# A change to a kernel

A Trainium2 kernel in raw Bass. Each change is traced through the code before it is run; then its result is given, and at the end why.

## The inputs

From the reference program:

~~~python
kernel_name = 'mk_adaln_attn_ffn_d2_seqx_r8_f1a274'
~~~

The reference program's inputs, by name, type and shape:

~~~text
x: float32 [4, 256, 256]
fside_BxSxS_0: float32 [4, 256, 256]
cond_512: float32 [4, 64]
L0_cond_w: float32 [256]
L0_cond_u: float32 [256]
L0_attn_Wq: float32 [256, 256]
L0_attn_Wk: float32 [256, 256]
L0_attn_Wv: float32 [256, 256]
L0_attn_Wo: float32 [256, 256]
L0_cond2_w: float32 [256]
L0_cond2_u: float32 [256]
L0_ffn_w1: float32 [1024, 256]
L0_ffn_g1: float32 [256]
L0_ffn_w2: float32 [1024, 256]
L0_ffn_g2: float32 [256]
L0_ffn_w3: float32 [256, 1024]
L0_ffn_g3: float32 [1024]
L1_cond_w: float32 [256]
L1_cond_u: float32 [256]
L1_attn_in_proj_w: float32 [1344, 256]
L1_attn_conv_w: float32 [768, 4]
L1_attn_conv_b: float32 [768]
L1_attn_dt_bias: float32 [64]
L1_attn_A_log: float32 [64]
L1_attn_D: float32 [64]
L1_attn_norm_w: float32 [512]
L1_attn_out_proj_w: float32 [256, 512]
L1_cond2_w: float32 [256]
L1_cond2_u: float32 [256]
L1_ffn_w_gate: float32 [8, 256]
L1_ffn_w1: float32 [8, 704, 256]
L1_ffn_w2: float32 [8, 256, 704]
L1_ffn_w3: float32 [8, 704, 256]
~~~

## The kernel

This version passes the check below. Parts that the changes do not touch are left out, as marked.

~~~python
import concourse.bass as bass
from concourse import mybir
from contextlib import ExitStack
from math import exp
P = 128
B, T, D = 4, 256, 256
N = B * T
CT = D // P
NT = N // P
HALF = 512
NCH = N // HALF
NH, HD = 16, 16
VW = 2 * HD
G4 = NH // 4
H = 1024
HT = H // P
DIN, NS, SH, SP_ = 512, 128, 64, 8
XT = DIN // P
Q = 32
NC = P // Q
HG = SH // 4
PROJ = DIN + DIN + 2 * NS + SH
NE, FF = 8, 704
# ... lines 24 to 40 left out
E30 = exp(30.0)
MAGIC = 1.5 * 2.0 ** 23
def build(nc, a, arow, ypair, out):
    F = mybir.dt.float32
    BF = mybir.dt.bfloat16
# ... lines 46 to 50 left out
    with ExitStack() as ctx:
        def sb(name, shape, dt=F):
            return ctx.enter_context(nc.sbuf_tensor(name, shape, dt))
# ... lines 54 to 57 left out
        arena = sb("arena", [P, ARENA])
        K = 1024
# ... lines 60 to 77 left out
        wu = sb("wu", [P, 4, 2, CT])
        inproj = sb("inproj", [P, CT, PROJ])
        outproj = sb("outproj", [P, XT, D])
# ... lines 81 to 86 left out
        cmask = sb("cmask", [P, NC])
        eps5 = sb("eps5", [P, 1])
        dskip = sb("dskip", [P, XT])
        normw = sb("normw", [P, XT])
        wgate = sb("wgate", [P, CT, NE])
        tf = sb("tf", [P, B])
        hf = sb("hf", [P, B])
        cb = sb("cb", [P, B])
        ew = sb("ewx", [P, 4, CT])
        dec, omd, dq, rdq = (sb(n, [P, 4, CT, B]) for n in ("dec", "omd", "dq", "rdq"))
# ... lines 97 to 104 left out
        magic, half, mhalf = (sb(n, [P, 1]) for n in ("magic", "half", "mhalf"))
        ss3, msq3, root3, rms3, peak3, den3, oscale3, iscale3 = \
# ... lines 107 to 116 stand in the diff
        def by_half(o):
            return arena[:, o * K:(o + 2) * K].rearrange("p (c a n) -> p c a n", c=NCH, a=CT)
# ... lines 119 to 124 left out
        pt_mid = [R[:, 3, c] for c in range(NCH)]
# ... lines 126 to 128 left out
        wo = arena[:, 25 * K + 512:26 * K + 512].rearrange("p (g n) -> p g n", g=4)
        nmx = sb("nmx", [P, 2, 4])
# ... lines 131 to 139 stand in the diff
            return [ffn(o + n * i, n) for i in range(2)]
        sqf = [ffn(c * K).rearrange("p (a n) -> p a n", a=CT) for c in range(2)]
# ... lines 142 to 157 left out
        xbd = [wide(12 * K + 512).rearrange("p h (c q) -> p h c q", c=NC), wide(14 * K + 512).rearrange("p h (c q) -> p h c q", c=NC)]
        es = arena[:, 6 * K:6 * K + 512].rearrange("p (c i h) -> p c i h", c=NC, i=NT)
# ... lines 160 to 165 left out
        xdt, hg, hgT = pair(20 * K + 512, 512), pair(21 * K + 512, 512), pair(22 * K + 512, 512)
        sqT = [arena[:, 23 * K + 512:24 * K], spent[:, 0:512]]
# ... lines 168 to 207 left out
        ub = sb("ub", [P, P], BF)
        oneb = sb("oneb", [P, P], BF)
# ... lines 210 to 213 left out
        oh = dmats[1][:, 384:384 + 2 * NT * NE].rearrange("p (s i e) -> p s i e", s=2, i=NT)
        mb = sb("mb", [P, NT, NE], BF)
        pick = dmats[1][:, 640:640 + 2 * NT * NE].rearrange("p (s i e) -> p s i e", s=2, i=NT)
# ... lines 217 to 235 left out
        PS = ctx.enter_context(nc.psum_tensor("PS", [P, 8, HALF], F))
        PSB = PS[:, :, :].rearrange("p b n -> p (b n)")
        def bank(i, n=HALF):
            return PS[:, i, 0:n]
        ld = {k: sem("ld_" + k) for k in ("x", "f", "f1", "cond", "const", "small", "ffn", "attn", "ssd", "gb", "route")}
# ... lines 241 to 247 left out
        NAMES = """dve_self act_self pool_self pe_sum dve_ones act_cond dve_fmin act_euk dve_fc dve_den act_guess dve_R dve_scan
# ... lines 249 to 252 left out
            pe_yo dve_hg act_opw pe_op pe_lg dve_mask pe_rank dve_tab pe_xtok act_xtok pe_xbt act_xbt act_si dve_hb
            pe_y act_y dve_tokv pe_ids dve_gid dve_out pe_up pe_w act_w dve_xdt dve_xw pe_s act_s act_xbd pe_t
            act_hgt act_rs dve_dec act_decay dve_rinv pe_r act_rT dve_num act_ekq act_ekvq act_sq act_yw
            dve_hqt dve_iden dve_msq dve_peak pe_rows pe_ss pool_made pool_osc pool_root dve_ht pe_ht""".split()
        S = {n: sem(n) for n in NAMES}
        def chained(eng, own):
            count = {}
            def done(ins, name=own):
                count[name] = count.get(name, 0) + 1
                ins.then_inc(S[name], 1)
                eng.wait_ge(S[name], count[name])
            return done
        def rows_of(s, q):
            return ypair[N * s + 2 * P * q:N * s + 2 * P * (q + 1), :].rearrange("(i p) n -> p i n", p=P)
        block = ctx.enter_context(nc.Block())
        @block.sync
        def _(sp):
# ... lines 270 to 277 stand in the diff
            for n, m in (("ident", ident), ("negmask", negmaskf), ("ugt", ugt), ("tri", tri),
                         ("step", step), ("iota", iota)):
                load(m[:], a[n], "const")
            load(wqkv, a["wqkv"], "attn")
            load(wo, a["wo"], "attn")
            load(hmask[:], a["hmask"], "attn")
            for n, m in (("inproj", inproj), ("outproj", outproj), ("convw", convw), ("convb", convb), ("dtb", dtb),
                         ("alog", alog), ("dskip", dskip), ("normw", normw), ("wgate", wgate), ("gtf", gtf), ("lef", lef),
                         ("cmask", cmask)):
                load(m[:], a[n], "ssd")
# ... lines 288 to 295 stand in the diff
                sp.wait_ge(S["act_atok"], c + 1)
                sp.dma_start(arow[512 * c:512 * (c + 1), :].rearrange("(i p) n -> p i n", p=P), rows[:, 4 * c:4 * c + 4, :])\
                    .then_inc(st_row, 16)
            sp.wait_ge(S["pe_op"], NT)
            sp.wait_ge(S["dve_tab"], 1)
            for n in range(FETCHES):
                r = n % RING
                if n >= RING:
                    sp.wait_ge(S["pe_y"], STEP_OF[n - RING] + 1)
                if n == 1:
                    sp.wait_ge(ld_xin[0], 16)
                e = sp.value_load(tab[0:1, n:n + 1], min_val=0, max_val=NE - 1)
                we = a["moe"][bass.ds(e, 1), :, :].rearrange("e p n -> (e p) n")
                sp.dma_start(ring[:, r, 0:CT * UPW], we[:, 0:CT * UPW]).then_inc(ld_ring[r], 16)
                sp.dma_start(ring[:, r, CT * UPW:EW], we[:, CT * UPW:EW]).then_inc(ld_dn[r], 16)
            sp.wait_ge(st_y, 16 * BLK)
            for q in range(4):
                sp.dma_start(y01[:, 0, 2 * q:2 * q + 2, :], rows_of(0, q)).then_inc(ld_y[q], 16)
            for i in range(0, NT, 2):
                sp.wait_ge(S["dve_out"], i // 2 + 1)
                sp.dma_start(out[P * i:P * (i + 2), :].rearrange("(i p) n -> p i n", p=P), xtok[:, i:i + 2, :])\
                    .then_inc(st_out, 16)
            sp.wait_ge(st_out, 16 * NT // 2)
        @block.gpsimd
        def _(pool):
# ... lines 321 to 324 left out
            pool.wait_ge(ld["gb"], 32)
# ... lines 326 to 341 left out
            def weighted(i):
# ... lines 343 to 345 left out
                pool.tensor_tensor(z3[i % 4], hh[i % 2], gb, ALU.mult).then_inc(S["pool_z3"], 1)
# ... lines 347 to 376 left out
            def masked_decay(i, half):
                pool.wait_ge(S["act_seg"], 4 * i + 2 * half + 2)
                pool.wait_ge(S["dve_tok"], i + 1)
# ... lines 380 to 389 stand in the diff
            masked_decay(0, 0)
            masked_decay(0, 1)
# ... lines 392 to 414 left out
        def _(act):
# ... lines 416 to 418 left out
            act.dma_start(wu[:], a["wu"]).then_inc(ld["small"], 16)
            sc.preload_act_table_set(LN_EXP)
            act.wait_ge(S["pe_sum"], 1)
            sc.activation(tf[:], bank(7, B), ACT.Exp, scale=-1.0).then_inc(S["act_cond"], 1)
            act.wait_ge(ld["small"], 16)
            done(sc.activation(ew[:], wu[:, :, 0, :], ACT.Exp))
            sc.activation(ew[:], ew[:], ACT.Exp, scale=-1.0).then_inc(S["act_exw"], 1)
            def decay(i):
# ... lines 427 to 429 left out
                if i >= 2:
                    act.wait_ge(S["dve_scan"], 2 * (i - 1))
                for n in range(4):
                    ct, b = divmod(n, 2)
                    sc.activation(dmats[i % 2][:, n * T:(n + 1) * T], notfirst[:], ACT.Copy,
                                  scale=dec[:, m, ct, 2 * c + b:2 * c + b + 1]).then_inc(S["act_decay"], 1)
            def scaled_inputs(i, w):
                m, c = divmod(i, 2)
                src, dst, name = ((ek, ekq, "act_ekq"), (ekv, ekvq, "act_ekvq"))[w]
                act.wait_ge(S["act_ek"], 2 * c + 1)
                if w:
                    act.wait_ge(S["dve_fc"], min(c, i) + 1)
                if i:
                    act.wait_ge(S["dve_scan"], 2 * i - 1 + w)
                for n in range(4):
                    ct, b = divmod(n, 2)
                    sc.activation(dst[:, n * T:(n + 1) * T], src[:, c, n * T:(n + 1) * T], ACT.Copy,
                                  scale=dq[:, m, ct, 2 * c + b:2 * c + b + 1]).then_inc(S[name], 1)
            def exp_inputs(c):
# ... lines 449 to 455 stand in the diff
            def bonus(i):
                m, c = divmod(i, 2)
                if i:
# ... lines 459 to 465 stand in the diff
                act.wait_ge(S["dve_den"], i + 1)
                done(sc.activation(db, df, ACT.Relu, bias=tiny[:, 0:1]))
                done(sc.activation(db, db, ACT.Ln, bias=tiny[:, 1:2]))
                sc.activation(db, db, ACT.Exp, scale=-1.0).then_inc(S["act_guess"], 1)
# ... lines 470 to 496 left out
            for w in range(3):
                wv = R[:, 1 + w].rearrange("p c n -> p (c n)")
                sc.activation(wv, wv, ACT.Tanh, scale=winv[:, w:w + 1]).then_inc(S["act_tanh"], 1)
            act.wait_ge(ld["attn"], 48)
            def queries(c, mt, b):
                act.wait_ge(S["pe_q"], CT * c + mt + 1)
                for e in range(2):
                    sc.activation(qT[e][:, c, mt, :], bank(b), ACT.Copy, scale=hmask[:, e:e + 1]).then_inc(S["act_q"], 1)
            def pt_copy(u):
# ... lines 506 to 512 left out
                sc.activation(pt(u)[:, 0:n], PSB[:, 4 * HALF:4 * HALF + n], ACT.Copy).then_inc(S["act_pt"], 1)
            def turned_sums(p):
                act.wait_ge(S["pe_r"], p + 1)
                sc.activation(rT[:, p % 2, :], PS[:, 6 + p % 2, 256:512], ACT.Copy).then_inc(S["act_rT"], 1)
# ... lines 517 to 561 left out
            for c in range(2):
                act.wait_ge(S["dve_A"], 3 + c)
                sc.activation(sqf[c], A[:, :, c * HALF:(c + 1) * HALF], ACT.Square).then_inc(S["act_sq"], 1)
            def sigmoid_tiles(g):
                lo, hi = ROUTE[g]
                act.wait_ge(S["dve_x"], X_FFN + hi)
                sc.activation(A[:, :, lo * P:hi * P], xT[:, :, lo * P:hi * P], ACT.Sigmoid).then_inc(S["act_sg"], 1)
            def silu(i):
                act.wait_ge(S["pool_osc"], i // 4 + 1)
                for k in (2 * i, 2 * i + 1):
# ... lines 572 to 574 left out
                    sc.activation(sw[k % 2], bank(2 * (k % 2)), ACT.Silu, scale=oscale[:, i, 0:1]).then_inc(S["act_sw"], 1)
# ... lines 576 to 584 left out
            def out_rows(i):
# ... lines 586 to 589 left out
                sc.activation(otok[i % 2], bank(4, D), ACT.Copy, scale=oscale3[:, i:i + 1])\
# ... lines 591 to 603 left out
                    sigmoid_x(2, 0)
            sigmoid_x(2, 1)
# ... lines 606 to 613 stand in the diff
            done(sc.activation(soft, soft, ACT.Exp, scale=-1.0))
            sc.activation(soft, soft, ACT.Ln, bias=1.0).then_inc(S["act_sp2"], 1)
            def conv_start(n):
                act.wait_ge(S["pe_xbc"], n + 4 if n < 3 else 2 * n + 2)
                k, b = XBC_ORDER[n], XBC_BANK[n]
                done(sc.activation(xc[:, k, :], PSB[:, b * HALF:(b + 2) * HALF], ACT.Identity,
                                   scale=convw[:, k, 3:4], bias=convb[:, k:k + 1]), "act_cv")
            def decay_exp(n):
                act.wait_ge(S["pe_w"], n + 1)
                b = 1 - n % 2
                if n < NC:
                    m = Q * (n + 1)
                    dst, src = ddt[0:m, n].rearrange("p i h -> p (i h)"), PS[0:m, b, :]
                elif n == NC:
                    dst, src = es.rearrange("p c i h -> p (c i h)"), bank(b)
                else:
                    dst, src = est.rearrange("p c i h -> p (c i h)"), bank(b, 256)
                sc.activation(dst, src, ACT.Exp).then_inc(S["act_w"], 1)
# ... lines 632 to 636 left out
            for n in range(NC + 2):
                decay_exp(n)
            for n in range(6):
                if n + 2 < 6:
                    conv_start(n + 2)
                act.wait_ge(S["dve_cv"], n + 1)
                k = XBC_ORDER[n]
# ... lines 644 to 649 stand in the diff
            def decays(i, q):
                act.wait_ge(S["pe_seg"], 2 * i + q // 2 + 1)
                if i >= 2 and q == 0:
                    act.wait_ge(S["pe_yd"], i - 1)
                sc.activation(lm[i % 2][:, 16 * q:16 * q + 16, :].rearrange("p h t -> p (h t)"), bank(q % 2), ACT.Exp)\
                    .then_inc(S["act_seg"], 1)
            def state(i, c):
# ... lines 657 to 659 left out
                sc.activation(sst[:, c - 1, :], bank(4 + (c - 1) % 2), ACT.Copy).then_inc(S["act_s"], 1)
            def by_chunk(i):
# ... lines 662 to 664 left out
                for c in range(NC):
                    last = sc.activation(xbd[i % 2][:, :, c, :], xdt[i % 2].rearrange("p (h q) -> p h q", h=SH), ACT.Copy,
                                         scale=cmask[:, c:c + 1])
                last.then_inc(S["act_xbd"], 1)
            def turned(i):
                act.wait_ge(S["pe_t"], i + 1)
# ... lines 671 to 684 stand in the diff
            for i in range(NT):
                if i + 1 < NT:
# ... lines 687 to 690 left out
                if i >= 2:
                    inverse_root(i - 2)
# ... lines 693 to 701 left out
                if i:
                    turned(i - 1)
# ... lines 704 to 711 stand in the diff
                act.wait_ge(S["pe_at"], c + 5)
                sc.activation(rows[:, 4 * c:4 * c + 4, :], PSB[:, (4 + 2 * c) * HALF:(6 + 2 * c) * HALF].rearrange("p (i n) -> p i n", i=4),
                              ACT.Copy).then_inc(S["act_atok"], 1)
            def token_x(c):
                act.wait_ge(S["pe_xtok"], c + 1)
                sc.activation(xtok[:, 4 * c:4 * c + 4, :], PSB[:, (4 + 2 * c) * HALF:(6 + 2 * c) * HALF].rearrange("p (i n) -> p i n", i=4),
                              ACT.Copy).then_inc(S["act_xtok"], 1)
# ... lines 719 to 725 left out
            sc.activation(wt[:, 1, :], delta[:], ACT.Sigmoid, scale=-1.0).then_inc(S["act_xtok"], 1)
            act.wait_ge(S["dve_tokv"], 1)
            sc.activation(tokv[:].rearrange("p s i h v b -> p (s i h) v b")[:, :, 1, :], here[:].rearrange("p i (h b) -> p (i h) b", h=2),
                          ACT.Copy, scale=pcol[:]).then_inc(S["act_xtok"], 1)
            sc.preload_act_table(ACT.Silu)
            def turned_block(b):
# ... lines 732 to 734 left out
                sc.activation(xbT[b % 2].rearrange("p k n -> p (k n)"), bank(6, 256), ACT.Copy).then_inc(S["act_xbt"], 1)
# ... lines 736 to 752 left out
            def result(b):
# ... lines 754 to 756 left out
                sc.activation(yb[b % YB], bank(7, 256), ACT.Copy).then_inc(S["act_y"], 1)
# ... lines 758 to 768 left out
            for i in range(NT):
                if i % 2 == 0:
                    act.wait_ge(ld_y[i // 2], 32)
                sc.activation(yw[:, i, :], y01[:, 1, i, :], ACT.Copy, scale=wt[:, 1, i:i + 1]).then_inc(S["act_yw"], 1)
        @block.vector
        def _(dve):
# ... lines 775 to 778 left out
            done(v.memset(notfirst[:, 0:1], 0.0), "dve_ones")
            done(v.memset(tiny[:, 0:1], -1e-8))
# ... lines 781 to 787 stand in the diff
            done(v.tensor_scalar(hf[:], tf[:], 0.5, 0.5, ALU.mult, ALU.add))
            done(v.tensor_scalar(cb[:], tf[:], 0.2, 0.8, ALU.mult, ALU.add))
            dve.wait_ge(S["act_exw"], 1)
            done(v.tensor_tensor(dec[:], ew[:].unsqueeze(3).broadcast_to([P, 4, CT, B]),
                                 hf[:].unsqueeze(1).unsqueeze(1).broadcast_to([P, 4, CT, B]), ALU.mult), "dve_dec")
# ... lines 793 to 795 left out
            smallest(0)
            done(v.reciprocal(rdq[:], dq[:]))
# ... lines 798 to 831 stand in the diff
                    done(v.scalar_tensor_tensor(df, df, 1e-8, db, ALU.max, ALU.mult))
                    done(v.scalar_tensor_tensor(df, df, 2.0, db, ALU.subtract, ALU.mult))
                if k == 6:
                    done(v.scalar_tensor_tensor(R[:, m, c, :], nf, -1.0, df, ALU.mult, ALU.mult), "dve_R")
# ... lines 836 to 839 left out
            def ternary_scales():
                dve.wait_ge(S["pe_sum"], 2)
                done(v.tensor_scalar(wsc[:], bank(6, 3), 1.0 / (D * H), None, ALU.mult))
# ... lines 843 to 890 left out
            def maxima(u):
# ... lines 892 to 895 left out
                src = PSB[:, 2 * (u % 2) * HALF:(2 * (u % 2) + 2) * HALF].rearrange("p (j s) -> p j s", j=4)
                done(v.tensor_reduce(nmx[:, u % 2, :], src[:, :, 0:P * (tt + 1)], X, ALU.max, negate=True), "dve_max")
            def gate_part(n):
                i, k = 1 + n // FRAME, n % FRAME
                for part in ((0,), (2,), (3,), (5, 6), ())[k]:
# ... lines 901 to 907 stand in the diff
                    inverse_sums(u // 2 - 1)
                maxima(u)
# ... lines 910 to 913 left out
                for n in PARTS[u]:
# ... lines 915 to 917 left out
                if u in (17, 18):
                    for i in (2 * u - 30, 2 * u - 29):
# ... lines 920 to 929 stand in the diff
                done(v.tensor_tensor(sl, sl, psum, ALU.add), name)
            dve.wait_ge(S["act_atanh"], 1)
            done(v.tensor_scalar(wat[:], wat[:], 0.5 / 127.0, None, ALU.mult))
            dve.wait_ge(ld["gb"], 32)
# ... lines 934 to 951 left out
            def quantised(c):
                cols = slice(c * HALF, (c + 1) * HALF)
# ... lines 954 to 1001 left out
            for s in range(NT + 6):
# ... lines 1003 to 1012 left out
                if 0 <= s - 1 < NT:
# ... lines 1014 to 1020 stand in the diff
            done(v.memset(eps5[:], 1e-5))
# ... lines 1022 to 1027 stand in the diff
            for n in range(6):
                dve.wait_ge(S["act_cv"], n + 1)
                k, b = XBC_ORDER[n], XBC_BANK[n]
                o = xc[:, k, :].rearrange("p (b t) -> p b t", b=B)
                s = PSB[:, b * HALF:(b + 2) * HALF].rearrange("p (b t) -> p b t", b=B)
                for back in (1, 2, 3):
                    done(v.scalar_tensor_tensor(o[:, :, back:], s[:, :, 0:T - back], convw[:, k, 3 - back:4 - back],
# ... lines 1035 to 1040 left out
                                 "dve_dt" if r and c else "dve_self")
                if 1 <= n <= NC:
# ... lines 1043 to 1048 stand in the diff
                return w.rearrange("p (h q) -> p h q", h=SH)
            def weighted(i, chunks):
# ... lines 1051 to 1092 left out
            def add_out(i):
                dve.wait_ge(S["act_rs"], i + 1)
                t2 = t1.rearrange("p (a n) -> p a n", a=CT)
                done(v.tensor_tensor(t2, PS[:, 3, 256:512].rearrange("p (a n) -> p a n", a=CT),
                                     rsb[i % 2].unsqueeze(1).broadcast_to([P, CT, P]), ALU.mult))
                sl = xT[:, :, i * P:(i + 1) * P]
                done(v.tensor_tensor(sl, sl, t2, ALU.add), "dve_x")
            def square_sum(i):
                dve.wait_ge(S["act_hgt"], 2 * i + 2)
                if i >= 2:
                    dve.wait_ge(S["pe_op"], i - 1)
                done(v.tensor_reduce(sq1[i % 2], sqT[i % 2].rearrange("p (l n) -> p n l", l=XT), X, ALU.add), "dve_sq")
# ... lines 1105 to 1110 left out
            for i in range(NT):
                if i:
                    gated(i - 1)
                if i >= 2:
                    square_sum(i - 2)
                if i + 1 < NT:
                    front_x(i + 1)
                if i >= 2:
                    add_out(i - 2)
                if i + 1 < NT:
                    front_b(i + 1)
            def gate_tiles(g):
                lo, hi = ROUTE[g]
                dve.wait_ge(S["act_sg"], 7 + g)
                a_ = A[:, :, lo * P:hi * P]
# ... lines 1126 to 1136 stand in the diff
                done(v.tensor_copy(lg[:, lo:hi, :], PS[:, ROUTE_BANK[g], NE * lo:NE * hi].rearrange("p (i e) -> p i e", e=NE)))
                for i in range(lo, hi):
                    done(v.max(top[:, i, :], lg[:, i, :]))
            def top_two(g):
                lo, hi = ROUTE[g]
                h, b48 = slice(lo, hi), [P, hi - lo, NE]
                for i in range(lo, hi):
                    done(v.max_index(tix[:, i, :], top[:, i, :], lg[:, i, :]))
                done(v.tensor_copy(tixf[:, h, 0:2], tix[:, h, 0:2]))
                for s in range(2):
                    done(v.tensor_tensor(oh[:, s, h, :], iota[:].unsqueeze(1).broadcast_to(b48),
# ... lines 1148 to 1167 stand in the diff
                                         pos[:, s, h].unsqueeze(2).broadcast_to(some), ALU.is_equal))
            def blocks():
                full, odd = fullodd[:, 0, :], fullodd[:, 1, :]
                dve.wait_ge(S["pe_rank"], 3)
                done(v.tensor_scalar(nunit[:], bank(2, NE), 1.0 / UNIT, 31.5 / UNIT, ALU.mult, ALU.add))
                done(v.tensor_scalar(full, bank(2, NE), 1.0 / P, -0.5 / P, ALU.mult, ALU.add))
# ... lines 1174 to 1178 left out
                each = [P, FETCHES, NE]
# ... lines 1180 to 1184 left out
                done(v.tensor_scalar(tab[:], tabu[:], NE - 1, None, ALU.bitwise_and), "dve_tab")
# ... lines 1186 to 1188 left out
            def tokens_of_blocks():
# ... lines 1190 to 1210 left out
                done(v.tensor_scalar(gid[:], oid[:], N - 1, None, ALU.bitwise_and), "dve_gid")
            top_values(0)
            top_two(0)
            add_out(NT - 1)
# ... lines 1215 to 1229 stand in the diff
                h = hb[s % 2]
                if kind == "whole":
# ... lines 1232 to 1238 left out
                elif kind == "two":
# ... lines 1240 to 1275 left out
        def _(pe):
            mm = nc.tensor.matmul
# ... lines 1278 to 1324 left out
            def scores(u):
# ... lines 1326 to 1333 left out
                ct, ch, t = g // 2, i // 4, (i % 4) * P
# ... lines 1335 to 1516 left out
            def gate_in(i):
                if i < 2:
                    pe.wait_ge(S["act_w"], NC + 1 + i)
# ... lines 1520 to 1541 left out
            def tokens_x(i):
                if 1 <= i <= 2:
                    pe.wait_ge(S["dve_xw"], i)
                if i >= 3:
                    pe.wait_ge(S["act_hgt"], 2 * (i - 2))
# ... lines 1547 to 1558 left out
            def segments(i, j):
# ... lines 1560 to 1564 left out
                for r in range(2):
                    rows, cols = slice(64 * r, 64 * r + 64), [slice(64 * c, 64 * c + 64) for c in range(2)]
# ... lines 1567 to 1588 left out
            def within(i):
# ... lines 1590 to 1599 left out
                for h in range(16):
                    for l in range(XT):
                        last = mm(PS[column(l), 6, h * Q:(h + 1) * Q], lm[i % 2][:, 16 * l + h, :],
                                  xbd[i % 2][:, 16 * l + h].rearrange("p c q -> p (c q)"), start=False, stop=(h == 15))
                last.then_inc(S["pe_yd"], 1)
            def between(i):
                pe.wait_ge(S["act_s"], SBEF[i] + 3)
                o = bank(7).rearrange("p (h c q) -> p h c q", h=16, c=NC)
                for c in range(1, NC):
                    for l in range(XT):
                        last = acc(o[column(l), :, c, :], [(xc[:, 5, chunk_of(i, c)], sst[:, c - 1, l * P:(l + 1) * P])])
                if i % 2:
                    o = bank(5).rearrange("p (h c q) -> p h c q", h=16, c=NC)
                    for c in range(NC):
                        for l in range(XT):
                            last = acc(o[column(l), :, c, :], [(xc[:, 5, chunk_of(i, c)], sst[:, NC - 1, l * P:(l + 1) * P])])
                last.then_inc(S["pe_yo"], 1)
            def turn(i):
                pe.wait_ge(S["dve_hg"], i + 1)
                pe.wait_ge(S["dve_xw"], min(i + 3, NT))
                pe.wait_ge(S["act_hgt"], 2 * i)
                for c in range(NC):
# ... lines 1622 to 1628 stand in the diff
                if i == 0:
                    pe.wait_ge(S["act_opw"], XT)
                for mt in range(CT):
                    acc(PS[:, 3, 256 + mt * P:256 + (mt + 1) * P],
                        [(outproj[:, l, mt * P:(mt + 1) * P], hgT[i % 2][:, l * P:(l + 1) * P]) for l in range(XT)])
            def mean_square(i):
                pe.wait_ge(S["dve_sq"], i + 1)
                acc(PS[:, 3, 0:P], [(ones[:], sq1[i % 2])], "pe_op")
# ... lines 1637 to 1641 left out
            for i in range(NT):
# ... lines 1643 to 1646 left out
                if i >= 2:
                    mean_square(i - 2)
# ... lines 1649 to 1661 left out
            def logits(g, tiles):
                pe.wait_ge(S["dve_A"], 7 + g)
                for i in tiles:
                    acc(PS[:, ROUTE_BANK[g], i * NE:(i + 1) * NE], [(A[:, kt, i * P:(i + 1) * P], wgate[:, kt, :]) for kt in range(CT)], "pe_lg")
            def token_rows(c):
                for i in range(4):
                    for ct in range(CT):
                        n = (4 + 2 * c) * HALF + i * D + ct * P
                        last = nc.tensor.transpose(PSB[:, n:n + P], A[:, ct, (4 * c + i) * P:(4 * c + i + 1) * P], ident[:])
                last.then_inc(S["pe_at"], 1)
            def ranks(g):
                pe.wait_ge(S["dve_mask"], g + 1)
                if g == 2:
# ... lines 1675 to 1681 stand in the diff
                pe.wait_ge(S["dve_tokv"], 3)
                for n in range(2 * NT):
                    for h in range(2):
                        last = mm(PS[UNIT * h:UNIT * h + UNIT, 0, 64:64 + 2 * BLK], posoh[:, n // NT, n % NT, :],
                                  tokv[:, n // NT, n % NT, h].rearrange("p v b -> p (v b)"), start=(n == 0), stop=(n == 2 * NT - 1))
                last.then_inc(S["pe_ids"], 1)
            def token_x(c):
                for i in range(4):
                    for ct in range(CT):
# ... lines 1691 to 1710 stand in the diff
            token_x(1)
            block_tokens()
# ... lines 1713 to 1773 left out
            def down_block(s):
# ... lines 1775 to 1789 left out
                else:
                    for f in range(FT):
                        for l in range(2 if kind == "two" else 1):
                            c = f * P + UNIT * l
                            last = mm(PS[UNIT * l:UNIT * l + UNIT, 7, 0:D], h[:, c:c + UNIT], down(FETCH[s] + l)[:, f, :],
# ... lines 1795 to 1808 left out
            down_block(BLK - 1)
XBC_BANK = (2, 4, 6, 2, 4, 6)
# ... lines 1811 to 1818 stand in the diff
ROUTE_BANK = (0, 1, 3)
# ... lines 1820 to 1822 left out
def arrange(x):
    import numpy as np
    f4 = np.float32
    def kt(w):
        return np.ascontiguousarray(w.reshape(-1, P, w.shape[-1]).transpose(1, 0, 2))
    def pv(v):
        return np.ascontiguousarray(v.reshape(-1, P).T)
# ... lines 1830 to 1832 left out
    o["xT"] = kt(x["x"].reshape(N, D).T)
    o["fT"] = kt(x["fside_BxSxS_0"].reshape(N, D).T).reshape(P, CT, NCH, HALF).transpose(0, 2, 1, 3).reshape(P, NCH, -1)
    o["condT"] = np.ascontiguousarray(x["cond_512"].T)
    mods = ("L0_cond", "L0_cond2", "L1_cond", "L1_cond2")
    o["wu"] = np.ascontiguousarray(np.stack([np.stack([pv(x[m + "_w"]), pv(x[m + "_u"])], 1) for m in mods], 1))
# ... lines 1838 to 1860 left out
    both = np.concatenate([w1[..., :full], w3[..., :full], w1[..., full:], w3[..., full:]], 3)
# ... lines 1862 to 1903 left out
~~~

## The check

Each version is built for the chip and then run in the instruction-level simulator with its race detector on. The run must end, and the outputs must be finite and agree with the reference within bounds. A version can fail by a data race, a semaphore race, a deadlock, NaN or inf, wrong values, a read of memory that it has not written, or a refusal by the build. The simulator fills memory that was never written with NaN and refuses most reads of bytes that still belong to an earlier tile. The race detector takes semaphore waits and drains, with what follows from them, as order. Queue order serves between TensorE's matmuls and transposes, except in the row-tile case below; on another engine it does not order a compute instruction's write after an earlier compute instruction's read, whatever the distance. It also counts as data races, when nothing orders them, two engines on one PSUM bank and 32-partition quadrant, reads included; two matmuls from different row tiles of one tiling mode into one bank and quadrant; and two Pool instructions in which different Q7 cores both read or both write the same 16 partitions, the cores being counted from each operand's start partition. A wait on an engine's compute instruction covers its earlier compute instructions. Most reads of SBUF or PSUM bytes last written under another tensor's name are refused, padding included.

## Change 1, to the kernel above

~~~diff
--- before.py
+++ after.py
@@ -107,10 +107,12 @@
             (sb(n, [P, NT]) for n in ("ss3", "msq3", "root3", "rms3", "peak3", "den3", "oscale3", "iscale3"))
         def halves(o):
             return arena[:, o * K:(o + 2) * K].rearrange("p (a n) -> p a n", a=CT)
-        fT, fc, ek, ekv = halves(0), halves(2), halves(4), halves(6)
+        fT = [arena[:, o * K:(o + 1) * K] for o in (7, 4)]
+        fc = [arena[:, o * K:(o + 1) * K] for o in (8, 5)]
+        ek, ekv = halves(9), halves(11)
         spent_abs = arena[:, 13 * K:15 * K]
-        sums = [arena[:, w:w + K] for w in range(8 * K, 12 * K, K)]
-        ekq, ekvq = arena[:, 12 * K:13 * K], sb("ekvq", [P, N])
+        sums = [arena[:, w:w + K] for w in range(0, 4 * K, K)]
+        ekq, ekvq = arena[:, 6 * K:7 * K], sb("ekvq", [P, N])
         tiny = sb("tiny", [P, 2])
         dmats = [sb(f"dmat{i}", [P, N]) for i in range(2)]
         wter = arena[:, 27 * K:30 * K].bitcast(BF).rearrange("p (w n) -> p w n", w=3)
@@ -131,9 +133,9 @@
         esum = sb("esum", [P, 2, 8])
         rinv = sb("rinv", [P, 2, 8])
         rT = sb("rT", [P, 2, 256])
-        gb = arena[:, 0:H]
-        diagg = arena[:, K:K + 2 * CT * P].rearrange("p (a l n) -> p a l n", a=CT, l=2)
-        FO = K + 2 * CT * P
+        gb = arena[:, 7 * K:8 * K]
+        diagg = arena[:, 8 * K:8 * K + 2 * CT * P].rearrange("p (a l n) -> p a l n", a=CT, l=2)
+        FO = 8 * K + 2 * CT * P
         def ffn(k, words=K):
             return arena[:, FO + k:FO + k + words]
         def two(o, n):
@@ -270,8 +272,8 @@
             def load(dst, src, group):
                 sp.dma_start(dst, src).then_inc(ld[group], 16)
             load(condT[:], a["condT"], "cond")
-            load(fT[:, 0, :], a["fT"][:, 0, :], "f")
-            load(fT[:, 1, :], a["fT"][:, 1, :], "f1")
+            load(fT[0], a["fT"][:, 0, :], "f")
+            load(fT[1], a["fT"][:, 1, :], "f1")
             for w, n in enumerate(("w1T", "w2T", "w3T")):
                 load(R[:, 1 + w].rearrange("p c n -> p (c n)"), a[n], "ffn")
             load(xT[:], a["xT"], "x")
@@ -288,8 +290,8 @@
             for n, m in (("uiota", uiota), ("within_of", within_of), ("again", again), ("iop", iop), ("pcol", pcol),
                          ("padrow", padrow), ("tcol", tcol)):
                 load(m[:], a[n], "route")
-            sp.wait_ge(S["dve_R"], 8)
-            sp.wait_ge(S["act_euk"], 16)
+            sp.wait_ge(S["dve_num"], 7)
+            sp.wait_ge(S["act_euk"], 14)
             load(gb, a["gb"], "gb")
             load(gcol[:], a["gcol"], "gb")
             for c in range(2):
@@ -380,10 +382,12 @@
                 part = lm[i % 2][:, 32 * half:32 * half + 32, :]
                 pool.tensor_tensor(part, part, gm[i % 2].unsqueeze(1).broadcast_to([P, 32, Q]), ALU.mult).then_inc(S["pool_m"], 1)
             pool.wait_ge(ld["ssd"], 12 * 16)
+            pool.wait_ge(S["dve_scan"], 16)
             for k in range(XT):
                 last = pool.tensor_scalar(diag[:, k, :], ident[:], dskip[:, k:k + 1], None, ALU.mult)
             last.then_inc(S["pool_made"], 1)
             pool.wait_ge(S["dve_dt"], 3)
+            pool.wait_ge(S["dve_num"], 8)
             steps(0)
             pool.wait_ge(S["pe_gate"], NT)
             steps(1)
@@ -449,7 +453,7 @@
                 act.wait_ge(S["dve_fmin"], c + 1)
                 sc.activation(ek[:, c, :], ek[:, c, :], ACT.Exp).then_inc(S["act_ek"], 1)
             def by_condition(c):
-                f4, s4 = (w[:, c, :].rearrange("p (a b t) -> p a b t", a=CT, b=B // NCH) for w in (fc, fT))
+                f4, s4 = (w[c].rearrange("p (a b t) -> p a b t", a=CT, b=B // NCH) for w in (fc, fT))
                 for b in range(B // NCH):
                     last = sc.activation(f4[:, :, b, :], s4[:, :, b, :], ACT.Copy, scale=cb[:, 2 * c + b:2 * c + b + 1])
                 last.then_inc(S["act_ek"], 1)
@@ -459,7 +463,7 @@
                     act.wait_ge(S["dve_num"], i)
                 for ct in range(CT):
                     cols = slice(ct * HALF, (ct + 1) * HALF)
-                    sc.activation(sums[0][:, cols], fT[:, c, cols], ACT.Exp, bias=wu[:, m, 1, ct:ct + 1])\
+                    sc.activation(sums[0][:, cols], fT[c][:, cols], ACT.Exp, bias=wu[:, m, 1, ct:ct + 1])\
                         .then_inc(S["act_euk"], 1)
             def reciprocal_guess(i):
                 db, df = sums[3], sums[2]
@@ -606,8 +610,7 @@
             act.wait_ge(ld["ssd"], 12 * 16)
             sc.preload_act_table_set(LN_EXP)
             done(sc.activation(anegb[:], alog[:], ACT.Exp), "act_exw")
-            for k in range(XT):
-                sc.activation(outproj[:, k, :], outproj[:, k, :], ACT.Copy, scale=normw[:, k:k + 1]).then_inc(S["act_opw"], 1)
+            reciprocal_guess(7)
             act.wait_ge(S["dve_dt"], 1)
             soft = ut.rearrange("p (i h) -> p i h", i=NT)
             done(sc.activation(soft, dt, ACT.Abs))
@@ -644,6 +647,8 @@
                 sc.activation(xc[:, k, :], xc[:, k, :], ACT.Silu).then_inc(S["act_xc"], 1)
                 if n:
                     gate_silu(n - 1)
+            for k in range(XT):
+                sc.activation(outproj[:, k, :], outproj[:, k, :], ACT.Copy, scale=normw[:, k:k + 1]).then_inc(S["act_opw"], 1)
             for i in range(5, NT):
                 gate_silu(i)
             sc.preload_act_table_set(LN_EXP)
@@ -671,14 +676,16 @@
                 if i >= 2:
                     act.wait_ge(S["pe_op"], i - 1)
                 src = bank(2).rearrange("p (c l t) -> p l c t", c=NC, l=XT)
-                sc.activation(hgT[i % 2].rearrange("p (l c t) -> p l c t", l=XT, c=NC), src, ACT.Copy).then_inc(S["act_hgt"], 1)
-                sc.activation(sqT[i % 2].rearrange("p (l c t) -> p l c t", l=XT, c=NC), src, ACT.Square).then_inc(S["act_hgt"], 1)
+                turns = [(hgT, ACT.Copy), (sqT, ACT.Square)]
+                for w, fn in turns if i < NT - 2 else turns[::-1] if i == NT - 2 else turns:
+                    sc.activation(w[i % 2].rearrange("p (l c t) -> p l c t", l=XT, c=NC), src, fn).then_inc(S["act_hgt"], 1)
             def inverse_root(i):
                 act.wait_ge(S["pe_op"], i + 1)
                 if i >= 2:
                     act.wait_ge(S["dve_x"], X_FFN + i - 1)
                 done(sc.activation(rsb[i % 2], bank(3, P), ACT.Ln, scale=1.0 / DIN, bias=eps5[:]))
                 sc.activation(rsb[i % 2], rsb[i % 2], ACT.Exp, scale=-0.5).then_inc(S["act_rs"], 1)
+            act.wait_ge(S["dve_R"], 8)
             for q in range(4):
                 decays(0, q)
             by_chunk(0)
@@ -704,8 +711,8 @@
                 if i >= NT - 2:
                     sigmoid_tiles(i - NT + 2)
                     sc.preload_act_table_set(LN_EXP)
+            inverse_root(NT - 2)
             turned(NT - 1)
-            inverse_root(NT - 2)
             inverse_root(NT - 1)
             sc.preload_act_table(ACT.Sigmoid)
             def token_rows(c):
@@ -781,7 +788,7 @@
             done(v.memset(tiny[:, 1:2], 1e-8))
             def smallest(c):
                 dve.wait_ge(ld[("f", "f1")[c]], 16)
-                done(v.tensor_scalar(ek[:, c, :], fT[:, c, :], 30.0, None, ALU.min), "dve_fmin")
+                done(v.tensor_scalar(ek[:, c, :], fT[c], 30.0, None, ALU.min), "dve_fmin")
             dve.wait_ge(S["act_cond"], 1)
             done(v.tensor_scalar(tf[:], tf[:], 1.0, None, ALU.add))
             done(v.reciprocal(tf[:], tf[:]))
@@ -798,34 +805,42 @@
             smallest(1)
             def values_in(c):
                 dve.wait_ge(S["act_ek"], 2 * c + 2)
-                done(v.tensor_tensor(ekv[:, c, :], ek[:, c, :], fc[:, c, :], ALU.mult), "dve_fc")
+                done(v.tensor_tensor(ekv[:, c, :], ek[:, c, :], fc[c], ALU.mult), "dve_fc")
             def first_input():
                 dve.wait_ge(S["act_ek"], 1)
                 by_batch = [P, CT, B // NCH, T]
                 done(v.tensor_tensor(ekq.rearrange("p (a b t) -> p a b t", a=CT, b=B // NCH),
                                      ek[:, 0, :].rearrange("p (a b t) -> p a b t", a=CT, b=B // NCH),
                                      dq[:, 0, :, 0:B // NCH].unsqueeze(3).broadcast_to(by_batch), ALU.mult))
+            def scan_sides(i, k):
+                m, c = divmod(i, 2)
+                nf, df = sums[1:3]
+                return m, c, dmats[i % 2], *((ekq, df, "act_ekq") if k == 1 else (ekvq[:], nf, "act_ekvq"))
+            def scan_forward(i, k):
+                m, c, dmat, x, y, name = scan_sides(i, k)
+                dve.wait_ge(S["act_decay"], 4 * (i + 1))
+                if k == 2:
+                    dve.wait_ge(S[name], 4 * (i + 1))
+                elif i:
+                    dve.wait_ge(S[name], 4 * i)
+                done(v.tensor_tensor_scan(y, dmat[:, 0:N], x, 0.0, ALU.mult, ALU.add))
+                ends = y.rearrange("p (a b t) -> p a b t", a=CT, b=2)[:, :, :, T - 1]
+                done(v.tensor_tensor(ends, ends, rdq[:, m, :, 2 * c:2 * c + 2], ALU.mult))
+            def scan_back(i, k):
+                m, c, dmat, x, y, name = scan_sides(i, k)
+                done(v.tensor_tensor_scan(y[:, 0:N - 1][:, ::-1], dmat[:, 1:N][:, ::-1], y[:, 0:N - 1][:, ::-1], y[:, N - 1:N],
+                                          ALU.mult, ALU.add), "dve_scan")
             def gate_step(i, k):
                 m, c = divmod(i, 2)
                 g, nf, df, db = sums
-                x, y, name = (ekq, df, "act_ekq") if k == 1 else (ekvq[:], nf, "act_ekvq")
-                dmat = dmats[i % 2]
                 if k in (1, 2):
-                    dve.wait_ge(S["act_decay"], 4 * (i + 1))
-                    if k == 2:
-                        dve.wait_ge(S[name], 4 * (i + 1))
-                    elif i:
-                        dve.wait_ge(S[name], 4 * i)
-                    done(v.tensor_tensor_scan(y, dmat[:, 0:N], x, 0.0, ALU.mult, ALU.add))
-                    ends = y.rearrange("p (a b t) -> p a b t", a=CT, b=2)[:, :, :, T - 1]
-                    done(v.tensor_tensor(ends, ends, rdq[:, m, :, 2 * c:2 * c + 2], ALU.mult))
-                    done(v.tensor_tensor_scan(y[:, 0:N - 1][:, ::-1], dmat[:, 1:N][:, ::-1], y[:, 0:N - 1][:, ::-1], y[:, N - 1:N],
-                                              ALU.mult, ALU.add), "dve_scan")
+                    scan_forward(i, k)
+                    scan_back(i, k)
                 if k == 0:
                     dve.wait_ge(S["act_euk"], CT * (i + 1))
                     done(v.scalar_tensor_tensor(df, g, E30, df, ALU.min, ALU.add), "dve_den")
                 if k == 3:
-                    done(v.scalar_tensor_tensor(g, g, E30, fc[:, c, :], ALU.min, ALU.mult))
+                    done(v.scalar_tensor_tensor(g, g, E30, fc[c], ALU.min, ALU.mult))
                     done(v.tensor_tensor(nf, nf, g, ALU.add), "dve_num")
                 if k == 5:
                     dve.wait_ge(S["act_guess"], i + 1)
@@ -901,7 +916,7 @@
                     gate_step(i, part)
                 if n == 3:
                     gate(0, 1)
-                if k == 4 and i < 7:
+                if k == 4 and i < 6:
                     gate_step(i + 1, 1)
             for u in range(32):
                 if u % 2 and u >= 3:
@@ -920,10 +935,13 @@
                         values(i, PS[:, 5, 256 * (i % 2):256 * (i % 2) + 256], 2 * u - 28)
                 if u % 2 == 0 and u >= 4:
                     normalise(u // 2 - 2)
+            scan_forward(7, 1)
             inverse_sums(15)
             normalise(14)
             add_attention(6)
+            scan_back(7, 1)
             normalise(15)
+            gate_step(7, 0)
             add_attention(7)
             def add_x(psum, mt, ch, name):
                 sl = xT[:, mt, ch * HALF:(ch + 1) * HALF]
@@ -1014,7 +1032,10 @@
                     peaks3(s - 1)
                 if s == 11:
                     gate(2, 0)
+                if s == NT + 4:
+                    scan_forward(7, 2)
             gate(2, 1)
+            scan_back(7, 2)
             dve.wait_ge(ld["ssd"], 12 * 16)
             dve.wait_ge(S["act_exw"], 2)
             done(v.tensor_scalar(anegb[:], anegb[:], -1.0, None, ALU.mult))
@@ -1022,6 +1043,7 @@
             dve.wait_ge(S["pe_dt"], NT)
             done(v.tensor_tensor(dt, bank(0).rearrange("p (i h) -> p i h", i=NT),
                                  dtb[:].unsqueeze(1).broadcast_to([P, NT, SH]), ALU.add), "dve_dt")
+            gate_step(7, 3)
             dve.wait_ge(S["act_sp2"], 1)
             done(v.scalar_tensor_tensor(dt, dt, 0.0, ut.rearrange("p (i h) -> p i h", i=NT), ALU.max, ALU.add))
             done(v.tensor_tensor(dA, dt, anegb[:].unsqueeze(1).broadcast_to([P, NT, SH]), ALU.mult), "dve_dt")
@@ -1043,6 +1065,8 @@
                     m = Q * n
                     dve.wait_ge(S["act_w"], n)
                     done(v.tensor_tensor(ddt[0:m, n - 1], ddt[0:m, n - 1], dt[0:m], ALU.mult))
+            gate_step(7, 5)
+            gate_step(7, 6)
             def per_head(w, m):
                 return w.unsqueeze(2).broadcast_to([m, SH, SP_])
             def heads(w):
@@ -1126,11 +1150,11 @@
                 r_ = R[:, 3, lo // 4].rearrange("p (a n) -> p a n", a=CT)[:, :, lo % 4 * P:((hi - 1) % 4 + 1) * P]
                 done(v.tensor_tensor(a_, a_, r_, ALU.mult), "dve_A")
             gate_tiles(0)
+            square_sum(NT - 2)
             gated(NT - 1)
-            square_sum(NT - 2)
+            add_out(NT - 2)
             gate_tiles(1)
             square_sum(NT - 1)
-            add_out(NT - 2)
             def top_values(g):
                 lo, hi = ROUTE[g]
                 dve.wait_ge(S["pe_lg"], (4, 6, 8)[g])
@@ -1148,20 +1172,18 @@
                                          tixf[:, h, s:s + 1].broadcast_to(b48), ALU.is_equal))
                 done(v.tensor_tensor(delta[:, h], top[:, h, 0], top[:, h, 1], ALU.subtract))
                 done(v.tensor_tensor(mb[:, h, :], oh[:, 0, h, :], oh[:, 1, h, :], ALU.add), "dve_mask")
-            def places(g):
-                lo, hi = ROUTE[g]
+            def places(lo, hi):
                 h = slice(lo, hi)
                 dve.wait_ge(ld["route"], 7 * 16)
-                dve.wait_ge(S["pe_rank"], (1, 2, 4)[g])
+                dve.wait_ge(S["pe_rank"], 4 if lo else 1)
                 for s in range(2):
-                    done(v.tensor_tensor(pick[:, s, h, :], PS[:, ROUTE_BANK[g], NE * lo:NE * hi].rearrange("p (i e) -> p i e", e=NE), oh[:, s, h, :],
-                                         ALU.mult))
+                    done(v.tensor_tensor(pick[:, s, h, :], PS[:, 3 if lo else 0, NE * lo:NE * hi].rearrange("p (i e) -> p i e", e=NE),
+                                         oh[:, s, h, :], ALU.mult))
                 done(v.tensor_reduce(rnk[:, :, h], pick[:, :, h, :], X, ALU.add))
                 done(v.tensor_scalar(quo[:, :, h], rnk[:, :, h], 1.0 / UNIT, -31.5 / UNIT, ALU.mult, ALU.add))
                 done(v.tensor_scalar(quo[:, :, h], quo[:, :, h], MAGIC, MAGIC, ALU.add, ALU.subtract))
                 done(v.scalar_tensor_tensor(pos[:, :, h], quo[:, :, h], -float(UNIT), rnk[:, :, h], ALU.mult, ALU.add))
-            def place_rows(g):
-                lo, hi = ROUTE[g]
+            def place_rows(lo, hi):
                 h, some = slice(lo, hi), [P, hi - lo, UNIT]
                 for s in range(2):
                     done(v.tensor_tensor(posoh[:, s, h, :], iop[:].unsqueeze(1).broadcast_to(some),
@@ -1215,15 +1237,13 @@
             top_values(1)
             gate_tiles(2)
             top_two(1)
-            places(0)
+            places(0, 4)
             top_values(2)
             top_two(2)
-            place_rows(0)
-            places(1)
-            place_rows(1)
+            place_rows(0, 4)
             blocks()
-            places(2)
-            place_rows(2)
+            places(4, 8)
+            place_rows(4, 8)
             tokens_of_blocks()
             def hidden_block(s):
                 kind, u, w = STEPS[s][0], 3 * (s % 2), sl[s % 2]
@@ -1622,7 +1642,7 @@
                     last = nc.tensor.transpose(PS[:, 2, c * P:(c + 1) * P], hg[i % 2][:, c * P:(c + 1) * P], ident[:])
                 last.then_inc(S["pe_t"], 1)
             def output(i):
-                pe.wait_ge(S["act_hgt"], 2 * i + 1)
+                pe.wait_ge(S["act_hgt"], 2 * i + (2 if i == NT - 2 else 1))
                 pe.wait_ge(S["dve_tok"], min(i + 3, NT))
                 if i >= NT - 2:
                     pe.wait_ge(S["dve_x"], X_FFN + i)
@@ -1675,7 +1695,7 @@
                     acc(bank(2, NE), [(oneb[:], mb[:, k, :]) for k in range(NT)], "pe_rank")
                 for i in range(*ROUTE[g]):
                     for k in range(i + 1):
-                        last = mm(PS[:, ROUTE_BANK[g], i * NE:(i + 1) * NE], ub[:] if k == i else oneb[:], mb[:, k, :], start=(k == 0), stop=(k == i))
+                        last = mm(PS[:, 3 if g else 0, i * NE:(i + 1) * NE], ub[:] if k == i else oneb[:], mb[:, k, :], start=(k == 0), stop=(k == i))
                 last.then_inc(S["pe_rank"], 1)
             def block_tokens():
                 pe.wait_ge(S["act_xtok"], 4)
@@ -1691,20 +1711,19 @@
                         n = (4 + 2 * c) * HALF + i * D + ct * P
                         last = nc.tensor.transpose(PSB[:, n:n + P], xT[:, ct, (4 * c + i) * P:(4 * c + i + 1) * P], ident[:])
                 last.then_inc(S["pe_xtok"], 1)
+            mean_square(NT - 2)
             logits(0, (0, 1))
             turn(NT - 1)
-            mean_square(NT - 2)
-            logits(0, (2,))
+            logits(0, (2, 3))
             output(NT - 1)
-            logits(0, (3,))
             mean_square(NT - 1)
+            ranks(0)
             logits(1, (4, 5))
             token_rows(0)
-            ranks(0)
             logits(2, (6, 7))
             ranks(1)
+            ranks(2)
             token_rows(1)
-            ranks(2)
             pe.wait_ge(S["act_atok"], 1)
             token_x(0)
             pe.wait_ge(S["act_atok"], 2)
@@ -1811,8 +1830,7 @@
 XBC_ORDER = (4, 5, 0, 1, 2, 3)
 SBEF = (0, 4, 7, 11, 14, 18, 21, 25)
 FRAME = 5
-TWICE = (6, 15, 24)
-PARTS = [range(u + sum(k < u for k in TWICE), u + 1 + sum(k <= u for k in TWICE)) for u in range(32)]
+PARTS = [range(u, min(u + 1, 6 * FRAME)) for u in range(32)]
 PEAK_BANK = (0, 2, 5, 0)
 ROWS_BANK = (2, 5)
 ROUTE = ((0, 4), (4, 6), (6, 8))
~~~

### Trace

**1. The hunks in order.**
- Arena: fT at 7K and 4K, fc at 8K and 5K, ek 9–11K, ekv 11–13K, sums 0–4K, ekq 6–7K; gb moves to 7K, diagg to 8K, FO to 8K+512.
- SP: split fT loads; the gb load waits `dve_num` 7 and `act_euk` 14.
- Pool: waits on `dve_scan` 16 before diag and on `dve_num` 8 before `steps(0)`.
- ACT: per-chunk fT/fc; `reciprocal_guess(7)` added; outproj scaling moved later; hgT/sqT order swapped at i = NT-2; a wait on `dve_R` 8 before decays; `inverse_root(NT-2)` before `turned(NT-1)`.
- DVE: scans split; gate step 7 spread over later code; PARTS shortened; tail order changed; `places` and `place_rows` take (lo, hi).
- PE: `output` waits 2i+2 at i = 6; ranks 1 and 2 go to bank 3; tail order changed.

**2. PARTS against gate steps.** `range(u, min(u + 1, 30))` gives n = 0..29, with u = 30 and 31 empty. `i = 1 + n // FRAME` runs 1..6. At n = 4, k = 4 and i = 1 issue scan 1 of step 2. At n = 24, i = 5 issues scan 1 of step 6. At n = 29, i = 6 fails `i < 6`. Step 7 then has `scan_forward(7,1)`, `scan_back(7,1)`, `gate_step(7,0)`, the two halves of scan 2, then parts 3, 5 and 6. Each part occurs once, and `dve_scan` ends at 16. The ACT calls around PARTS are left out, so whether another `reciprocal_guess(7)` exists cannot be read.

**3. Does the gb load overwrite live inputs?** gb covers fT[0], last read by `bonus(6)`, whose two activations bring `act_euk` to 14. diagg covers half of fc[0], last read in `gate_step(6,3)`, which brings `dve_num` to 7. Pool waits `ld["gb"]` 32, and SP issued those loads after both waits. Both numbers match.

**4. Do FFN buffers meet ek or ekv?** FO is 8K+512, over the old fc[0], ek and ekv. ACT's last `scaled_inputs` reads precede its `turned_sums(15)`. DVE waits `act_rT` 16 in `normalise(15)` before the FFN, and a wait on an ACT compute instruction covers its earlier compute instructions.

**5. Late gate 7.** `gate_step(7,0)` adds into df and raises `dve_den` to 8. `reciprocal_guess(7)` waits for it and raises `act_guess` to 8. Part 5 waits 8. `scan_forward(7,2)` waits `act_ekvq` 32. Part 3 reads fc[1] and sums[0]; Pool's `steps(0)` waits `dve_num` 8. decays wait `dve_R` 8. The placements of lm, ddt, dt, ut and the body of `steps` are left out; nothing printed shows an overlap. es at 6K meets ekq, but ekq's last reader is `scan_forward(7,1)`, long before `act_w`.

**6. The swap at i = 6.** sqT is written first (`act_hgt` 13), hgT second (14). `output(6)` waits 2·6+2 = 14. `square_sum(6)` waits 14. `turn(7)` waits 14. Reuse of sqT[0] is behind `pe_op` 5, which is `mean_square(4)`, itself behind `dve_sq` 5. Sound.

**7. Tail, first part: is there a cycle?** PE `mean_square(6)` waits `dve_sq` 7, met by `square_sum(6)` before `gated(7)`. `inverse_root(6)` waits `pe_op` 7, then `turned(7)` waits `pe_t` 8 from `turn(7)`, after `gated(7)`. `add_out(6)` waits `act_rs` 7. `output(7)` waits `dve_x` X_FFN+7, met by that add_out. `square_sum(7)` needs `act_hgt` 16, from `turned(7)`. Then `mean_square(7)`, `inverse_root(7)`, `add_out(7)`. No cycle appears.

**8. Bank 3 in that part.** `mean_square(6)` follows `output(6)`, which waited X_FFN+6, so `add_out(5)` and `inverse_root(5)` have finished with the bank. `output(7)` waits for `add_out(6)`, which followed `act_rs` 7. `logits(2)` writes bank 3 after `dve_A` 9, and `gate_tiles(2)` follows `add_out(7)` on DVE, each with its own wait. Those hold.

**9. ranks(0), bank 0.** It waits `dve_mask` 1. DVE's `top_values(0)` copied bank 0 to lg before `top_two(0)` raised the mask. Its next reader, `places(0,4)`, waits `pe_rank` 1. Tiles 4 and 5 no longer share it. The order closes.

**10. ranks(1), bank 3.** The PE order is now:
`logits(2, (6, 7))`, `ranks(1)`, `ranks(2)`.
ranks has `pe.wait_ge(S["dve_mask"], g + 1)`, so g = 1 waits 2. It then writes `PS[:, 3 if g else 0, i * NE:(i + 1) * NE]`, bank 3 columns 32..47, on all four quadrants.
The DVE order is: `gate_tiles(2)`, `top_two(1)` (mask reaches 2), `places(0, 4)`, `top_values(2)`, `top_two(2)` (mask reaches 3).
`top_values(2)` waits `pe_lg` 8 and runs `tensor_copy` from `PS[:, ROUTE_BANK[2], 48:64]`, with `ROUTE_BANK = (0, 1, 3)`: bank 3 again.

**11. Is there an order between those two?** Could PE finish `ranks(1)` before the copy? DVE's waits after mask 2 are `ld["route"]`, `pe_rank` 1 in `places(0,4)` and `pe_lg` 8. `pe_rank` 1 is `ranks(0)`, and `pe_lg` 8 is the last matmul of `logits(2)`, just before `ranks(1)`. None covers `ranks(1)`, which brings `pe_rank` to 2. Could the copy finish before PE starts? `ranks(1)` needs only mask 2, raised before the copy was issued; only mask 3 follows the copy, and on PE `ranks(2)` alone waits for it. No order exists either way. Before the change `ranks(1)` wrote bank 1, so the pair never met.

**12. Do disjoint columns excuse it?** The Trainium skill's PSUM page says to guard by bank and quadrant, not address; a TensorE write and a VectorE read at disjoint columns of one bank and quadrant still collide. The values would survive logically, since start clears bits only, but the check counts the conflict.

**13. Remaining places.** `ranks(2)` waits mask 3, after `top_values(2)`. Its bank 2 total is `pe_rank` 3 and its ranks are 4; `blocks` waits 3 and reads bank 2, while `places(4,8)` waits 4. Those counts are right. posoh is built for all 8 tiles through slices 0..4 and 4..8.

**14. Weighing.** The waits of gate 7 and the tail close where printed. The one open pair is PE `ranks(1)` writing bank 3 against DVE `top_values(2)` reading it, unordered on every schedule. The forecast is a data race reported on PSUM bank 3.

Verdict before the run: it fails with a data race (chance of passing: 4 in 100).

### Result

The version failed with a data race.

~~~text
PsumBankConflict: PSUM bank conflict (core 0): DVE READ(PS) and the earlier PE WRITE(PS) both use PSUM bank 3, partitions 0-31, and nothing orders them: the earlier instruction is PE instruction #2519 and engine DVE is only synchronized with PE instructions through #2508.
Prior Instruction I-6886 :  PE Matmult out=[dt.float32@PS_set+1576:[[4096, 128], [1, 8]]] in=[dt.bfloat16@mb_set+40:[[64, 128], [1, 8]], dt.bfloat16@ub_set:[[128, 128], [1, 128]]] start_tensor_calc=False stop_tensor_calc=True tile_size=(128, 128) tile_position=(0, 0)  update:S[pe_rank]++1
Current Instruction I-3552 : DVE TensorCopy wait:S[pe_lg]>=8 out=[dt.float32@lg_set+48:[[64, 128], [1, 16]]] in=[dt.float32@PS_set+1584:[[4096, 128], [1, 16]]]  update:S[dve_self]++1
~~~

## Trying a fix

Steps 10 and 11 found it: I-6886 writes column 40 of bank 3, the end of `ranks(1)`, 11 matmuls past #2508, covered by `pe_lg` 8; I-3552 is `top_values(2)`'s copy. `ranks(1)` must wait `dve_mask` 3, which follows that copy; bank 3 stays shared.

~~~diff
--- before.py
+++ after.py
@@ -1691,5 +1691,5 @@
                 last.then_inc(S["pe_at"], 1)
             def ranks(g):
-                pe.wait_ge(S["dve_mask"], g + 1)
+                pe.wait_ge(S["dve_mask"], 3 if g else 1)
                 if g == 2:
                     acc(bank(2, NE), [(oneb[:], mb[:, k, :]) for k in range(NT)], "pe_rank")
~~~

`top_two(2)` raises `dve_mask` to 3 after the bank 3 copy, so both later rank groups start behind that read. No cycle follows: before mask 3, DVE needs only `pe_rank` 1 and `pe_lg` 8, both issued ahead of `ranks(1)`. `places(4, 8)` still waits `pe_rank` 4, and `ranks(0)` keeps mask 1. The remaining risk is a later fault in left-out routing or expert code that this race hid. Chance of passing: 88 in 100.

The patched version passed the check.

The run confirms that waiting for `dve_mask` 3 cures the race and reveals no further fault; the patched version was not run on a chip. "Must wait `dve_mask` 3" is too strict: `ranks(1)` gives up its overlap with `places(0, 4)`, `top_values(2)` and `top_two(2)`, although it only had to be ordered against the copy. A separate count on that copy could be narrower. "DVE needs only" holds for the PE counts between mask 2 and mask 3; DVE also waits `ld["route"]` there.

## Why change 1 failed

Two engines must be ordered on one bank and quadrant, even at disjoint columns. The rule is in the check, and the Trainium skill's PSUM page gives it for the chip: such accesses at once raise an error, and the read may be wrong.

In the passing kernel `ROUTE_BANK[1]` kept `ranks(1)` in bank 1. A chip could meet this collision when the two overlap in time; neither version was run on one.

The trace in hindsight. Steps 10 and 11 decided it: the pair, the bank and the missing order are those of the message.

Step 9, "Tiles 4 and 5 no longer share it", is false: they never used bank 0, since `ROUTE_BANK[1]` is 1.

Steps 2, 4 and 5 rested partly on left-out lines (the ACT calls around PARTS, those of `scaled_inputs` among them, the body of `steps` and some arena placements). The pass of the patched version supports their closings, and those of the tail order in steps 6 to 8, in the simulator only.

To carry over. When a matmul output is moved to another PSUM bank, list every read and write that another engine makes in the same 32-partition quadrants of that bank, and check that waits order each of them before or after the moved write, whatever the columns.
